# A change to a kernel

A Trainium2 kernel in raw Bass. Each change is traced through the code before it is run; then its result is given, and at the end why.

## The inputs

From the reference program:

~~~python
kernel_name = 'mk_prb_d4_jaxref_r8_d00b11'
~~~

The reference program's inputs, by name, type and shape:

~~~text
L0_attn_x: float32 [1, 1024, 256]
L0_attn_Wqd: float32 [256, 64]
L0_attn_Wqu: float32 [64, 256]
L0_attn_Wqr: float32 [64, 1024]
L0_attn_Wkvd: float32 [256, 64]
L0_attn_Wku: float32 [64, 256]
L0_attn_Wvu: float32 [64, 256]
L0_attn_Wkr: float32 [256, 64]
L0_attn_Wo: float32 [256, 256]
L0_ffn_W_gate: float32 [16, 256]
L0_ffn_W_qkv: float32 [768, 256]
L1_attn_Ws: float32 [256, 32]
L1_attn_Wa: float32 [256, 32]
L1_attn_Wo: float32 [256, 256]
L1_attn_bo: float32 [256]
L1_ffn_SU_ug: float32 [256]
L1_ffn_SU_dp: float32 [1024]
L1_ffn_Wscale_ug: float32 [2048]
L1_ffn_Wscale_dp: float32 [256]
L1_ffn_W_up: float32 [1024, 256]
L1_ffn_W_gate: float32 [1024, 256]
L1_ffn_W_down: float32 [256, 1024]
L2_attn_w_qkv: float32 [768, 256]
L2_attn_w_out: float32 [256, 256]
L2_ffn_gate_w: float32 [8, 256]
L2_ffn_w_gate: float32 [8, 128, 256]
L2_ffn_w_up: float32 [8, 128, 256]
L2_ffn_w_down: float32 [8, 256, 128]
L2_ffn_sh_gate: float32 [256, 256]
L2_ffn_sh_up: float32 [256, 256]
L2_ffn_sh_down: float32 [256, 256]
L2_ffn_se_gate_w: float32 [1, 256]
L3_attn_Wq: float32 [256, 256]
L3_attn_bq: float32 [256]
L3_attn_Wk: float32 [256, 256]
L3_attn_bk: float32 [256]
L3_attn_Wv: float32 [256, 256]
L3_attn_bv: float32 [256]
L3_attn_Wg: float32 [256, 256]
L3_attn_bg: float32 [256]
L3_ffn_w1: float32 [704, 256]
L3_ffn_w2: float32 [704, 256]
L3_ffn_w3: float32 [256, 704]
~~~

## The kernel

This version passes the check below. Parts that the changes do not touch are left out, as marked.

~~~python
from contextlib import ExitStack
import numpy as np
import concourse.bass as bass
from concourse import mybir
F32, F32R, BF16 = mybir.dt.float32, mybir.dt.float32r, mybir.dt.bfloat16
ALU = mybir.AluOpType
ACT = mybir.ActivationFunctionType
AX = mybir.AxisListType.X
P = 128
T, D = 1024, 256
NT, DC = T // P, D // P
HALF = 512
H, HD, RD, LAT = 16, 16, 64, 64
GH = 4
NG = H // GH
HV, VW = HD + 1, 32
RANK = 32
INTER, E, F3 = 1024, 8, 704
FC = INTER // P
# ... lines 20 to 22 left out
Q_PARTS = (0, 0, 0, 1, 1, 2)
K_PARTS = (0, 1, 2, 0, 1, 0)
STACK = len(Q_PARTS) * HD
# ... lines 26 to 48 left out
def is_mla(i):
    return i < 2 * NG and i % 2 == 0
def is_shared(i):
    return i < 2 * NG and i % 2 == 1
# ... lines 53 to 60 stand in the diff
        products += [("rope", ROPE_AT[i, kt], k) for k in range(4)]
    if (i, kt) == (2 * NG - 1, 1):
        products += [("wdn", u) for u in range(FC // 2)]
    return products
def max_window(i, first):
    if i == 1:
        return [(0, kt) for kt in range(KEY_KT, max_end(1))]
# ... lines 68 to 74 left out
        if (i, kt) in window:
# ... lines 76 to 80 left out
    through, n = {}, 0
    for name, count in names:
        n += count
        through[name] = n
    return through
def build(nc, ins, out):
    with ExitStack() as ctx:
# ... lines 88 to 94 left out
        def sem(name):
            return ctx.enter_context(nc.semaphore(name))
# ... lines 97 to 99 left out
        xn = sb("xn", [P, NT, D])
        xnT = sb("xnT", [P, DC, T])
        fT = sb("fT", [P, DC, T])
# ... lines 103 to 105 left out
        Kg = sb("Kg", [P, T], BF16)
# ... lines 107 to 109 left out
        OT = sb("OT", [P, T])
        WA = sb("WA", [P, 7186])
        WB = sb("WB", [P, 4352])
        identf = sb("identf", [P, P])
# ... lines 114 to 121 left out
        ln = sb("ln", [P, 5, NT])
# ... lines 123 to 133 left out
        gam = sb("gam", [P, 12])
# ... lines 135 to 139 left out
        Q1, K1 = over("OT", "Q1", [P, T]), over("Ks", "K1", [P, T])
        up_high, up_low = over("Vh", "up_high", [P, DC, INTER]), over("WB", "up_low", [P, DC, INTER])
        gt_high, gt_low = over("xn", "gt_high", [P, DC, INTER]), over("Ks", "gt_low", [P, DC, INTER], 4 * T)
        xh_high, xh_low = over("xnT", "xh_high", [P, DC, T]), over("fT", "xh_low", [P, DC, T])
# ... lines 144 to 157 left out
        psA = ctx.enter_context(nc.psum_tensor("psA", [P, 2, 2 * HALF], F32))
        psD = ctx.enter_context(nc.psum_tensor("psD", [P, 2, HALF], F32))
        psO = ctx.enter_context(nc.psum_tensor("psO", [P, 2 * HALF], F32))
# ... lines 161 to 174 left out
        w_o0, w_g0, w_qkv0 = part(DC, D), part(DC, H), part(DC, 3 * D)
# ... lines 176 to 185 left out
        w_up, w_dn, ws_dp = part(DC, INTER), part(FC, D), part(D)
        part = carve(Ks[:, 4 * T:])
        w_gt, h256, w_o1, w_sa = part(DC, INTER), part(DC, D), part(DC, D), part(DC, 2 * RANK)
# ... lines 189 to 199 left out
        qk1 = gate[0:2 * RANK, 0, :]
# ... lines 201 to 206 left out
        def split_place(u):
            if u < 2:
                b = (Pr[:, 6 * T:6 * T + 3 * HALF], WA[:, w_qkv0_at:w_qkv0_at + 3 * HALF])[u]
                return (slot(Pr, 2), xnT[:, 1, :])[u], b.bitcast(BF16).rearrange("p (s t) -> p s t", s=3)
            b = 2560 * (u % 3)
            return (Pr[:, b:b + T],
                    Pr[:, b + T:b + 2560].bitcast(BF16).rearrange("p (s t) -> p s t", s=3))
# ... lines 214 to 263 left out
        def maxima(i):
            return i + 1 if i < 2 * NG else (2 * NG + 1 if i == "L1" else i + 2)
        def maxima_of(i):
            return 2 * NG + 1 if i == "L1" else maxima(i)
# ... lines 268 to 274 stand in the diff
            + [("xnT2", DC), ("qk2", 4), ("v2", 2), ("cT", 1)]
            + [(f"att{i}", A_GROUP) for i in GROUPS[2]] + [("oT2", DC), ("gate2", E + DC)]
# ... lines 277 to 284 stand in the diff
                    if nxt is not None and kt == max_end(nxt):
                        names.append((f"mrow{nxt}", 1))
                    g, units = beside(groups, i, kt)
                    for item in beside_products(i, kt):
                        names.append(("".join(map(str, item[:2])), 1))
                    names.append((f"max{g} at {i}.{kt}", len(units)))
                    if kt == 1 and i - 1 in groups:
# ... lines 292 to 298 stand in the diff
        PRE0 = [("lat",), ("kr",), ("nope", 0), ("rope", 0), ("nope", 2), ("rope", 1), ("gq", 0)]
        among = {4: ("qr2",), 23: ("router",), 26: ("v0",), 33: ("nope", 1), 36: ("nope", 3)}
        for k, item in enumerate(first_max):
# ... lines 302 to 304 left out
        DU = numbered(
# ... lines 306 to 312 left out
        def d_place(n):
            banks = [psD[:, 0, :], psD[:, 1, :], psO[:, 0:HALF], psO[:, HALF:2 * HALF]]
            for first, last in WIDE:
                if first < n <= last:
                    k = (n - first - 1) % 4
                    return banks[k], n - 4 if n - 4 > first else (first if k < 2 else 0)
                if last < n <= last + 2:
                    return banks[(n - 1) % 2], last
            return banks[(n - 1) % 2], n - 2
        x_in = [sem(f"x_in{u}") for u in range(NT // 2)]
        consts_in, w0_in, w1_in, w2_in, w3_in, moe_in, w1b_in, w3m_in = (
# ... lines 324 to 330 stand in the diff
        ed_cut, ed_split, hid2_cut, hid2_split = (sem(n) for n in ("ed_cut", "ed_split", "hid2_cut", "hid2_split"))
        x2_cut, x2_split, piece_cut, piece_split = (sem(n) for n in ("x2_cut", "x2_split", "piece_cut", "piece_split"))
        dn_cut, dn_split, hid1_cut, hid1_split = (sem(n) for n in ("dn_cut", "dn_split", "hid1_cut", "hid1_split"))
        parts1_ready, xh_split = sem("parts1_ready"), sem("xh_split")
        up_cut, gt_cut, xh_cut, low1_ready = sem("up_cut"), sem("gt_cut"), sem("xh_cut"), sem("low1_ready")
        ident_in, w0b_in = sem("ident_in"), sem("w0b_in")
        dve_step, pool_step = sem("dve_step"), sem("pool_step")
        v_cleared, rotated, zeros_ready = sem("v_cleared"), sem("rotated"), sem("zeros_ready")
        ln_var, ln_std, xn_ready = sem("ln_var"), sem("ln_std"), sem("xn_ready")
        kr_ready, rope_sum, rope_high, rope_low = sem("kr_ready"), sem("rope_sum"), sem("rope_high"), sem("rope_low")
        nope_low, nope_stored, rope_stored = sem("nope_low"), sem("nope_stored"), sem("rope_stored")
        kr_in, kr2_in, kr_sum = sem("kr_in"), sem("kr2_in"), sem("kr_sum")
        rope_placed, first_rest_in, nope_cut = sem("rope_placed"), sem("first_rest_in"), sem("nope_cut")
        first_in = [sem(f"first_in{n}") for n in range(2)]
        spare_ready, first_sum, qr2_ready = sem("spare_ready"), sem("first_sum"), sem("qr2_ready")
        rt_shift, rt_exp, ksel_ready = sem("rt_shift"), sem("rt_exp"), sem("ksel_ready")
        split_done, late_split_done = sem("split_done"), sem("late_split_done")
        split_stored = [sem(f"split_stored{n}") for n in range(3)]
        mla_in, rest_in = ([sem(f"{s}{n}") for n in range(2)] for s in ("mla_in", "rest_in"))
        shared_in = [sem(f"shared_in{n}") for n in range(2)]
        stack_in = [sem(f"stack_in{n}") for n in range(4)]
        max_ready, mrow_in = sem("max_ready"), sem("mrow_in")
        pv_done, masked = sem("pv_done"), sem("masked")
        butterflies, had_ready, ones1_ready = sem("butterflies"), sem("had_ready"), sem("ones1_ready")
        se_args, se_ready, comb_ready, comb_out = (
            sem(n) for n in ("se_args", "se_ready", "comb_ready", "comb_out"))
        comb_in = [sem(f"comb_in{e}") for e in range(E)]
        high3_ready = sem("high3_ready")
        low3_ready, hid_split = sem("low3_ready"), sem("hid_split")
        w3m_cut, w3m_split = sem("w3m_cut"), sem("w3m_split")
        hid_cut = sem("hid_cut")
        gsum_ready, quantised = sem("gsum_ready"), sem("quantised")
        gated, cum_ready, y3_ready, stored = sem("gated"), sem("cum_ready"), sem("y3_ready"), sem("stored")
# ... lines 364 to 368 left out
        def _(sp):
# ... lines 370 to 400 left out
            halves = [slice(half * HALF, (half + 1) * HALF) for half in range(2)]
# ... lines 402 to 549 left out
        def _(pool):
# ... lines 551 to 574 left out
            pool.tensor_tensor(wq_low[:], WA[:, 2 * DC * P:2 * DC * P + 2 * T], wq_high[:],
                               ALU.subtract).then_inc(q_parts_ready, 1)
            pool.wait_ge(kr_ready, 1)
            pool.tensor_tensor(Kr2[0:RD, :], kr, slot(Kr, 0, RD).bitcast(F32), ALU.subtract).then_inc(kr_ready, 1)
            def rope_add(p):
                pool.wait_ge(d_drained, DU[f"rope{p}"])
                v, b = rope_place(p)
                pool.tensor_tensor(v, v, b, ALU.add).then_inc(rope_sum, 1)
            def rope_rest(p):
                pool.wait_ge(rope_high, p + 1)
                v, b = rope_place(p)
                pool.tensor_tensor(v.bitcast(F32R), v, b, ALU.subtract).then_inc(rope_low, 1)
            def nope_rest(u):
                pool.wait_ge(a_drained, A[f"nope{u}"])
                high_part, v = nope_place(u)
                pool.tensor_tensor(v.bitcast(F32R), v, high_part, ALU.subtract).then_inc(nope_low, 1)
# ... lines 591 to 595 left out
            def split_step(u, k, done=split_done):
# ... lines 597 to 603 left out
                else:
                    pool.tensor_tensor(b[:, 2], v, b[:, 1], ALU.subtract).then_inc(done, 1)
# ... lines 606 to 640 left out
                            pool.wait_ge(w1_in, 16 * N_W1)
                        for step in steps_1[STEPS_AT[kt]:STEPS_AT[kt + 1]]:
                            butterfly(*step)
# ... lines 644 to 653 stand in the diff
            clear_values()
            split(5, A["xnT2"] + 3, done=late_split_done)
            split(6, A["xnT2"] + 4, done=late_split_done)
# ... lines 657 to 666 left out
            for e in range(E):
# ... lines 668 to 670 left out
                pool.wait_ge(a_drained, A["oT2"] + e + 1)
# ... lines 672 to 674 left out
            pool.tensor_tensor(ed_low[:, 0:E // 2], w_ed[:, 0:E // 2], ed_high[0][:], ALU.subtract).then_inc(ed_split, 1)
            pool.wait_ge(w3m_cut, 1)
            pool.tensor_tensor(w3m_low[:], w3m, w3m_high[:], ALU.subtract).then_inc(w3m_split, 1)
            for c in range(DC):
                pool.wait_ge(cum_ready, c + 1)
                pool.wait_ge(d_drained, DU["v3"] + 2 * (c + 1))
                pool.tensor_tensor(slot(Qs, 4 + c), slot(Qs, c), slot(Qs, 6 + c), ALU.mult).then_inc(y3_ready, 1)
        @block.scalar
        def _(act):
            n = [0]
            def take():
                n[0] += 1
                act.wait_ge(a_filled, n[0])
                return psA[:, (n[0] - 1) % 2, :]
            def copy_units(dsts):
# ... lines 690 to 695 stand in the diff
                    act.wait_ge(ln_var, norms[0])
                    s = slice(u * NT // pieces, (u + 1) * NT // pieces)
                    act.activation(ln[:, 1, s], ln[:, 0, s], ACT.Sqrt).then_inc(ln_std, 1)
            norms = [0]
            def value_units():
                for u in range(2):
                    src = take().rearrange("p (j h d) -> p j h d", j=4, h=H)
                    for j in range(4):
                        op = act.activation(Vh_heads(4 * u + j)[:, :, 0:HD], src[:, j], ACT.Copy)
                    op.then_inc(a_drained, 1)
            def attention(groups):
                for i in groups:
                    for kt in range(NT):
                        s = NT * i + kt
# ... lines 710 to 716 stand in the diff
                        q0 = kt * P
                        if kt < NT // 2:
                            for h in range(GH):
                                src = take()
                                act.activation(place[:, h, q0:T], src[:, q0:T], ACT.Exp,
                                               scale=score_scale(i)).then_inc(a_drained, 1)
                        else:
                            for h in range(0, GH, 2):
                                src = take().rearrange("p (h t) -> p h t", h=2)
                                act.activation(place[:, h:h + 2, q0:T], src[:, :, q0 - HALF:HALF], ACT.Exp,
# ... lines 727 to 737 stand in the diff
                    act.dma_start(Qr[MLA_ONE:MLA_ONE + 1, 0:GH * T].bitcast(F32), mrow[:]).then_inc(mrow_in, 16)
                else:
                    o = stack_place(i)
                    act.dma_start(Qs[:].bitcast(BF16)[STACK:STACK + 1, o:o + GH * T], mrowb[:]).then_inc(mrow_in, 16)
            def rope_cut(p):
# ... lines 743 to 751 left out
                act.activation(b.bitcast(F32R), v, ACT.Copy).then_inc(rope_high, 1)
            def nope(u):
# ... lines 754 to 757 left out
                high_part, v = nope_place(u)
                act.activation(v, src, ACT.Copy)
                act.activation(high_part.bitcast(F32R), src, ACT.Copy).then_inc(a_drained, 1)
            def output(i):
                act.wait_ge(pv_done, NT * (i + 1))
                if f"o{i - 1}" in DU:
                    act.wait_ge(d_drained, DU[f"o{i - 1}"])
                if i == GROUPS[2][0]:
                    act.wait_ge(comb_out, 16)
                act.activation(OT[:], psO[:], ACT.Copy).then_inc(o_drained, 1)
# ... lines 768 to 770 left out
            act.activation(wq_high[:], WA[:, 2 * DC * P:2 * DC * P + 2 * T], ACT.Copy).then_inc(wq_high_ready, 1)
            src = take()
            act.activation(lat[:], src, ACT.Copy)
            act.activation(lat_parts[0:LAT, :], src[0:LAT, :], ACT.Copy).then_inc(a_drained, 1)
            src = take()
            act.activation(nope_place(0)[0].bitcast(F32R), src, ACT.Copy).then_inc(nope_cut, 1)
            act.activation(nope_place(0)[1], src, ACT.Copy).then_inc(a_drained, 1)
            act.wait_ge(kr_sum, 1)
            act.activation(slot(Kr, 0, RD), kr, ACT.Copy)
            act.activation(slot(Kr, 1, RD), kr, ACT.Copy).then_inc(kr_ready, 1)
            src = take()
            act.activation(nope_place(2)[0].bitcast(F32R), src, ACT.Copy).then_inc(nope_cut, 1)
            rope_cut(0)
            act.activation(nope_place(2)[1], src, ACT.Copy).then_inc(a_drained, 1)
            rope_cut(1)
            for item in PRE0:
                if item == ("nope", 1) or item == ("nope", 3):
                    nope(item[1])
                elif item[0] == "qr2":
                    act.wait_ge(rope_placed, 2)
                    act.activation(Qr2[0:RD, :], Qr[0:RD, 0:GH * T].bitcast(F32), ACT.Copy).then_inc(qr2_ready, 1)
                elif item[0] == "gq":
                    copy_units([split_place(item[1])[0]])
                elif item[0] == "router":
                    act.activation(rt[:, 0, :], take()[:, 0:NT * H], ACT.Copy).then_inc(a_drained, 1)
# ... lines 796 to 799 left out
            act.activation(rt[:, 2, :], rt[:, 1, :], ACT.Exp).then_inc(rt_exp, 1)
            maxima_row(0)
            act.wait_ge(split_stored[0], 16)
# ... lines 803 to 829 stand in the diff
            for m in range(FC):
                src = take()
                if m >= 2:
                    act.wait_ge(d_drained, DU["pv1"] + 2 * (m - 1))
# ... lines 834 to 837 left out
                else:
                    act.wait_ge(d_filled, DU["pv1"])
                    half = slice(m * FC // 2, (m + 1) * FC // 2)
                    act.activation(dn_high[:, half], w_dn[:, half], ACT.Copy).then_inc(dn_cut, 1)
# ... lines 842 to 865 left out
            act.wait_ge(a_filled, A[f"att{LAST}"])
            for c in range(DC):
                act.activation(x2_high[:, c, :], xnT[:, c, :], ACT.Copy).then_inc(x2_cut, 1)
# ... lines 869 to 871 left out
            for m in range(E + DC):
                src = take()
                if m >= 2:
                    act.wait_ge(d_drained, DU["gsum"] + 2 * (m - 1))
# ... lines 876 to 878 left out
                if m >= DC:
                    act.activation(hid2_high[:, m - DC, :], slot(Qs, m - DC), ACT.Copy).then_inc(hid2_cut, 1)
                if m == E - 1:
                    act.wait_ge(moe_in, 16 * N_MOE)
                    for half in range(2):
                        act.activation(ed_high[half][:], w_ed[:, half * E // 2:(half + 1) * E // 2],
                                       ACT.Copy).then_inc(ed_cut, 1)
            act.wait_ge(w3m_in, 16 * N_W3M)
            act.wait_ge(d_filled, DU["up2"])
            act.activation(w3m_high[:], w3m, ACT.Copy).then_inc(w3m_cut, 1)
            std()
            srcs = []
            for c in range(DC):
                srcs.append(take())
                act.activation(xn_high[:, c, :], srcs[c], ACT.Copy).then_inc(high3_ready, 1)
            for c in range(DC):
                act.activation(xnT[:, c, :], srcs[c], ACT.Copy).then_inc(a_drained, 1)
            act.wait_ge(w3_in, 16 * N_W3)
            for c in range(DC):
                act.activation(slot(Qs, c), take(), ACT.Identity, bias=su[:, DC + c:DC + c + 1]).then_inc(a_drained, 1)
# ... lines 899 to 902 left out
            def cut(m):
# ... lines 904 to 917 left out
        def _(dve):
            n = [0]
            steps = [0]
            def take():
                n[0] += 1
                dve.wait_ge(d_filled, n[0])
                return d_place(n[0])[0]
# ... lines 925 to 938 left out
            def norm(tiles=(0, NT)):
                js, s = range(*tiles), slice(*tiles)
                for j in js:
                    op = dve.bn_aggr(mv[:, j, :], stat[:, j, :])
                link(op)
                dve.tensor_scalar(ln[:, 0, s], mv[:, s, 1], EPS_LN, None, ALU.add).then_inc(ln_var, 1)
                norms[0] += 1
                dve.wait_ge(ln_std, norms[0])
                link(dve.reciprocal(ln[:, 2, s], ln[:, 1, s]))
                link(dve.tensor_tensor(ln[:, 3, s], ln[:, 0, s], ln[:, 2, s], ALU.mult))
                link(dve.tensor_tensor(ln[:, 3, s], ln[:, 3, s], ln[:, 1, s], ALU.add))
                link(dve.tensor_scalar(ln[:, 3, s], ln[:, 3, s], 0.5, None, ALU.mult))
                link(dve.reciprocal(ln[:, 4, s], ln[:, 3, s]))
                for j in js:
                    dve.tensor_scalar(xn[:, j, :], x[:, j, :], mv[:, j, 0:1], ln[:, 4, j:j + 1],
                                      ALU.subtract, ALU.mult).then_inc(xn_ready, 1)
            norms = [0]
            def rope(p):
# ... lines 957 to 960 left out
                elif p == 5:
                    dve.wait_ge(a_drained, A["gq1"])
                for dst, table in zip(rope_place(p), (cos, sin)):
                    for half in range(2):
                        c = slice(half * HALF, (half + 1) * HALF)
                        dve.tensor_tensor(dst[:, c], take(), table[:, c], ALU.mult).then_inc(d_drained, 1)
# ... lines 967 to 974 left out
            def split(u, filled, rows=P):
# ... lines 976 to 981 left out
                dve.tensor_tensor(b[:, 2], v, b[:, 1], ALU.subtract).then_inc(split_done, 1)
# ... lines 983 to 993 left out
            def maxima_rows(dst, rows):
                if max_n[0] > 1:
                    dve.wait_ge(mrow_in, 16 * (max_n[0] - 1))
                src = take()
# ... lines 998 to 1005 stand in the diff
                    cols = slice(g * GH * HD, (g + 1) * GH * HD)
                    shared = is_shared(i)
                    dst = otmp[:] if shared else xn[:, 4 * b:4 * b + 4, cols].rearrange("p j (h d) -> p j h d", h=GH)
                    dve.tensor_tensor(dst, src[:, :, :, 0:HD], rec[:].unsqueeze(3).broadcast_to([P, 4, GH, HD]),
                                      ALU.mult).then_inc(d_drained, 1)
                    dve.wait_ge(d_drained, n[0])
                    if shared:
                        xs = x[:, 4 * b:4 * b + 4, cols].rearrange("p j (h d) -> p j h d", h=GH)
                        link(dve.tensor_tensor(xs, xs, otmp[:], ALU.add))
                    if i == 2 * NG - 1:
                        stats((4 * b, 4 * b + 4))
# ... lines 1017 to 1025 left out
            def magnitudes():
# ... lines 1027 to 1032 left out
                dve.tensor_reduce(gam[0:last, 3:4], w33[0:last, full, :], AX, ALU.add,
                                  apply_absolute_value=True).then_inc(gsum_ready, 1)
            def attention(groups):
                def maxima_row(i):
                    negated_maxima(GH)
                    maxima_rows(mrow if is_mla(i) else mrowb, GH * NT)
# ... lines 1039 to 1044 stand in the diff
                        if nxt is not None and kt == max_end(nxt):
                            maxima_row(nxt)
                        if (i, kt) == (2 * NG - 1, 1):
# ... lines 1048 to 1055 stand in the diff
                        if (i, kt) in ROPE_AT:
                            rope(ROPE_AT[i, kt])
                        row_maxima(beside(groups, i, kt)[1])
                        if kt == 1 and i - 1 in groups:
# ... lines 1060 to 1068 stand in the diff
                dve.tensor_tensor(xs, xs, src, ALU.add).then_inc(d_drained, 1)
            def gated_up(dst, gate_rows, half, scale=None):
                src = take()
                c = slice(half * HALF, (half + 1) * HALF)
                r = gate_rows.shape[0]
                if scale is None:
# ... lines 1075 to 1089 left out
            def query_latent():
                dve.wait_ge(a_drained, A["lat"])
                dve.tensor_tensor(lat_parts[LAT:P, :], lat[0:LAT, :], lat_parts[0:LAT, :],
                                  ALU.subtract).then_inc(q_parts_ready, 1)
# ... lines 1094 to 1101 left out
            def router():
                logits, shifted = (rt[:, k, :].rearrange("p (j h) -> p j h", h=H) for k in range(2))
                small = rt[:, 3, :].rearrange("p (k j) -> p k j", j=NT)
                dve.wait_ge(a_drained, A["router"])
                link(dve.tensor_reduce(small[:, 0], logits, AX, ALU.max))
                top = small[:, 0].unsqueeze(2).broadcast_to([P, NT, H])
                dve.tensor_tensor(shifted, logits, top, ALU.subtract).then_inc(rt_shift, 1)
# ... lines 1109 to 1112 left out
            def gates():
                e_x, ind = (rt[:, k, :].rearrange("p (j h) -> p j h", h=H) for k in (2, 5))
                small = rt[:, 3, :].rearrange("p (k j) -> p k j", j=NT)
                dve.wait_ge(rt_exp, 1)
                link(dve.tensor_reduce(small[:, 2], e_x, AX, ALU.add))
                link(dve.reciprocal(small[:, 3], small[:, 2]))
                link(dve.tensor_copy(sel[:, :, 0, :], ind))
                link(dve.tensor_tensor(sel[:, :, 1, :], ind, small[:, 3].unsqueeze(2).broadcast_to([P, NT, H]), ALU.mult))
            def selected(j):
                by_dim = lambda v: v.rearrange("p (s d h) -> p s d h", s=2, h=H)
                by_head = lambda v: v.rearrange("p (s h d) -> p s h d", s=2, h=H)
                w = sel[:, j].unsqueeze(3).broadcast_to([P, 2, H, HD])
                dve.tensor_tensor(by_dim(kv_tmp).rearrange("p s d h -> p s h d"), by_head(take()), w,
                                  ALU.mult).then_inc(d_drained, 1)
                dve.wait_ge(d_drained, n[0])
                link(dve.tensor_reduce(kvs[:, j], by_dim(kv_tmp), AX, ALU.add))
# ... lines 1129 to 1143 left out
            for item in PRE0:
# ... lines 1145 to 1149 left out
                    key_rope()
                elif item[0] == "router":
                    router()
# ... lines 1153 to 1164 stand in the diff
                dve.tensor_reduce(mx[:, j, part, 0:1], take()[:, 0:w], AX, ALU.max).then_inc(d_drained, 1)
# ... lines 1166 to 1174 stand in the diff
                link(dve.reciprocal(rec[:, 0, 0:1], src[:, D:D + 1]))
                dve.scalar_tensor_tensor(x[:, j, :], src[:, 0:D], rec[:, 0, 0:1], x[:, j, :],
                                         ALU.mult, ALU.add).then_inc(d_drained, 1)
# ... lines 1178 to 1180 left out
            def hidden_low(m):
                dve.wait_ge(hid1_cut, m + 1)
                dve.tensor_tensor(hid1_low[:, m, :], slot(Qs, m), hid1_high[:, m, :], ALU.subtract).then_inc(hid1_split, 1)
            for m in range(FC):
                dve.wait_ge(a_drained, A["s1"] + m + 1)
# ... lines 1186 to 1207 left out
            dve.tensor_copy(lr[:, 0, :], take()[:, 0:NT * NR]).then_inc(d_drained, 1)
# ... lines 1209 to 1229 left out
            dve.tensor_copy(gam[:, 4:8], src[:, 0:4]).then_inc(d_drained, 1)
            for c in range(DC):
                dve.wait_ge(x2_cut, c + 1)
                dve.tensor_tensor(x2_low[:, c, :], xnT[:, c, :], x2_high[:, c, :], ALU.subtract).then_inc(x2_split, 1)
# ... lines 1234 to 1246 left out
            for m in range(E + DC):
# ... lines 1248 to 1257 left out
                if m == E:
                    dve.wait_ge(ed_cut, 2)
                    dve.tensor_tensor(ed_low[:, E // 2:E], w_ed[:, E // 2:E], ed_high[1][:], ALU.subtract).then_inc(ed_split2, 1)
# ... lines 1261 to 1263 left out
            dve.tensor_copy(gam[:, 11:12], gam[:, 10:11]).then_inc(quantised, 1)
# ... lines 1265 to 1276 left out
            for c in range(DC):
                dve.wait_ge(a_drained, A["xnT3"] - DC + c + 1)
                dve.tensor_tensor(xn_low[:, c, :], xnT[:, c, :], xn_high[:, c, :], ALU.subtract).then_inc(low3_ready, 1)
            for c in range(DC):
                dve.wait_ge(a_drained, A["xnT3"] + c + 1)
# ... lines 1282 to 1287 left out
            for c in range(DC):
                dve.wait_ge(a_drained, A["k3"] + c + 1)
# ... lines 1290 to 1292 left out
            def hidden3_low(m):
                r = f3_rows(m)
                dve.wait_ge(hid_cut, m + 1)
                dve.tensor_tensor(slot(hid_low, m, r), slot(Ks, m, r), slot(hid_high, HIGH_PLACES[m], r),
                                  ALU.subtract).then_inc(hid_split, 1)
            for m in range(F3C):
                dve.wait_ge(a_drained, A["g3"] + m + 1)
# ... lines 1300 to 1310 left out
        def _(pe):
            na, nd = [0], [0]
            def a_unit():
                na[0] += 1
                if na[0] > 2:
                    pe.wait_ge(a_drained, na[0] - 2)
                return psA[:, (na[0] - 1) % 2, :]
# ... lines 1318 to 1323 left out
            def at(name_a, name_d):
                assert name_a is None or na[0] == A[name_a], (name_a, na[0])
                assert name_d is None or nd[0] == DU[name_d], (name_d, nd[0])
            def product(dst, terms, start=True, stop=True):
# ... lines 1328 to 1336 stand in the diff
                op.then_inc(a_filled, 1)
            def features_half(weights, rhs, half, chunks=None):
                dst = d_unit()
                c = slice(half * HALF, (half + 1) * HALF)
                terms = [(weights(k), rhs(k, c)) for k in (chunks or range(DC))]
                product(dst[0:terms[0][0].shape[1], :], terms).then_inc(d_filled, 1)
            def normed(k, c):
                return xnT[:, k, c]
            def cols(w, a, b):
                return lambda k: w[:, k, a:b]
            def transposed(src, ready=None):
                for c in range(DC):
                    dst = a_unit()
                    for j in range(NT):
# ... lines 1351 to 1356 stand in the diff
                    dst = a_unit()
                    beside_ = d_unit() if logits is not None and u == 0 else None
                    for j in range(4):
                        op = product(dst[:, j * D:(j + 1) * D],
                                     [(lhsT(k, tile_cols(4 * u + j)), rhs(k)) for k in chunks])
                        if beside_ is not None:
# ... lines 1363 to 1366 left out
                    op.then_inc(a_filled, 1)
# ... lines 1368 to 1385 left out
            def maxima_transpose(i, heads):
                pe.wait_ge(max_ready, maxima_of(i))
                dst = d_unit()
                pe.transpose(dst[0:heads * NT, 0:P], mneg[:, 0:heads, :].rearrange("p h j -> p (h j)"),
                             identf[:]).then_inc(d_filled, 1)
# ... lines 1391 to 1400 left out
            def score_units(i, kt):
                rows = MLA_ONE + 1 if is_mla(i) else STACK + 1
                def one(heads):
# ... lines 1404 to 1413 left out
                    op.then_inc(a_filled, 1)
                step = 1 if kt < NT // 2 else 2
                return [list(range(h, h + step)) for h in range(0, GH, step)], one
            def values_product(i, kt, halves):
                s = NT * i + kt
                pe.wait_ge(masked, s + 1)
                if kt == 0 and i > 0:
                    pe.wait_ge(o_drained, i)
                for half in halves:
                    if kt * P >= (half + 1) * HALF:
                        continue
                    lo, hi = max(kt * P, half * HALF), (half + 1) * HALF
                    last_kt = hi // P - 1
                    for h in range(GH):
                        e = Pr[:, ((s % 2) * GH + h) * T + lo:((s % 2) * GH + h) * T + hi]
                        op = pe.matmul(psO[h * VW:(h + 1) * VW, lo:hi], values(i, kt, h), e,
                                       start=kt == 0, stop=kt == last_kt, tile_position=(0, h * VW),
# ... lines 1431 to 1439 stand in the diff
                    op.then_inc(d_filled, 1)
            def arrived(i):
# ... lines 1442 to 1448 left out
                elif is_shared(i):
                    pe.wait_ge(shared_in[(i // 2) % 2], 16 * SHARED_DMAS * (i // 4 + 1))
                    pe.wait_ge(a_drained, A["gk"])
                else:
                    pe.wait_ge(stack_in[i % 4], 16 * STACK_DMAS)
            def attention(groups):
                if groups[0] > 0:
                    arrived(groups[0])
                    for j, part, h0, nh, w in MAX_UNITS:
# ... lines 1458 to 1463 stand in the diff
                    if is_mla(i):
                        if i == 0:
# ... lines 1466 to 1473 left out
                    for kt in range(NT):
                        if i == 2 * NG - 1 and kt == OUT0_KT:
# ... lines 1476 to 1483 stand in the diff
                        point, points = 0, len(heads) + (0 if behind is None else 1 + (len(heads) > 2))
                        def some_maxima(p):
                            for unit in ahead[p * len(ahead) // points:(p + 1) * len(ahead) // points]:
# ... lines 1487 to 1489 left out
                                if unit[0] == "kv":
# ... lines 1491 to 1515 left out
                        if kt == 1 and i - 1 in groups:
                            output_transposes(i - 1)
# ... lines 1518 to 1525 stand in the diff
                    op = product(dst[:, k * D:(k + 1) * D], terms(tile_cols(2 * u + k)))
                op.then_inc(d_filled, 1)
            def expert_weights_transpose():
                pe.wait_ge(comb_ready, 1)
                dst = a_unit()
# ... lines 1531 to 1533 left out
                op.then_inc(a_filled, 1)
# ... lines 1535 to 1544 left out
            def selected_unit(j):
                product(d_unit(), [(xnT[:, k, tile_cols(j)], w_qkv0[:, k, D:3 * D]) for k in range(DC)]).then_inc(d_filled, 1)
            def shared_key():
# ... lines 1548 to 1552 left out
                op.then_inc(a_filled, 1)
# ... lines 1554 to 1562 left out
            pe.wait_ge(a_drained, A["xnT0"])
            latents = lambda k, c: lat[:, c]
            for item in PRE0:
# ... lines 1566 to 1572 left out
                elif item[0] == "nope":
                    u = item[1]
                    pe.wait_ge(zeros_ready, 1)
                    pe.wait_ge(a_drained, A["lat"])
# ... lines 1577 to 1583 left out
                elif item[0] in ("logits", "router"):
# ... lines 1585 to 1591 left out
                    else:
                        last.then_inc(a_filled, 1)
# ... lines 1594 to 1604 left out
                    j, part, h0, nh, w = item[2]
                    maxima_unit(0, j, h0, nh, w, part)
            maxima_transpose(0, GH)
# ... lines 1608 to 1620 stand in the diff
                op = pe.matmul(dst[:, 0:w], high(Q1[0:3 * RANK, tile_cols(j)]),
                               high(K1[0:3 * RANK, part * HALF:part * HALF + w]),
                               start=True, stop=not diagonal)
# ... lines 1624 to 1632 left out
            for kt in range(NT):
# ... lines 1634 to 1638 left out
                op.then_inc(a_filled, 1)
            at("s1", "mrowL1")
            pe.wait_ge(a_drained, A["s1"])
# ... lines 1642 to 1644 left out
            pe.wait_ge(xh_split, DC)
            pe.wait_ge(low1_ready, 2 * DC)
# ... lines 1647 to 1666 left out
            pe.wait_ge(a_drained, A["xnT2"])
# ... lines 1668 to 1674 left out
            pe.matmul(d_unit()[:, 0:4], onesf[:], gam[:, 0:4], start=True, stop=True).then_inc(d_filled, 1)
            pe.wait_ge(d_drained, DU[f"o{LAST}"])
# ... lines 1677 to 1679 left out
            def weights2(m, g):
                low = egu_low[:, g] if m < E else (sg_low, su_low)[g][:]
# ... lines 1682 to 1727 left out
            cut = lambda k, c: (xn_high, xn_low)[k // DC][:, k % DC, c]
# ... lines 1729 to 1803 left out
~~~

## The check

Each version is built for the chip and then run in the instruction-level simulator with its race detector on. The run must end, and the outputs must be finite and agree with the reference within bounds. A version can fail by a data race, a semaphore race, a deadlock, NaN or inf, wrong values, a read of memory that it has not written, or a refusal by the build. The simulator fills memory that was never written with NaN and refuses most reads of bytes that still belong to an earlier tile.

## Change 1, to the kernel above

~~~diff
--- before.py
+++ after.py
@@ -53,8 +53,9 @@
 def head_group(i):
     return i // 2 if i < 2 * NG else i - 2 * NG
 ROPE_AT = {(0, 0): 2, (0, 1): 3, (1, 5): 4, (2, 0): 5, (3, 5): 6, (4, 0): 7}
-KV_AT = {(0, 0): range(0, NT // 2), (0, 1): range(NT // 2, NT)}
-KEY_KT = 2
+KV_FIRST = range(0, NT // 2)
+KV_AT = {(0, 0): range(NT // 2, NT)}
+KEY_KT = 1
 def beside_products(i, kt):
     products = [("kv", j) for j in KV_AT.get((i, kt), ())]
     if (i, kt) in ROPE_AT:
@@ -268,7 +269,7 @@
         A_GROUP = 4 * GH + 4 * GH // 2
         A = numbered(
             [("xnT0", DC), ("lat", 1), ("nope0", 1), ("nope2", 1), ("gq0", 1), ("router", 1), ("v0", 2), ("nope1", 1),
-             ("nope3", 1), ("half of the first", GH * KEY_KT), ("gk", 1), ("gq1", 1), ("att0", A_GROUP - GH * KEY_KT)]
+             ("nope3", 1), ("half of the first", GH * KEY_KT), ("gq1", 1), ("gk", 1), ("att0", A_GROUP - GH * KEY_KT)]
             + [(f"att{i}", A_GROUP) for i in GROUPS[0][1:-1]]
             + [("half of the last", GH * OUT0_KT), ("oT0", DC), (f"att{2 * NG - 1}", A_GROUP - GH * OUT0_KT)]
             + [("xnT1", DC), ("qk1", 1), ("v1", 2), ("xh", DC), ("s1", NT), ("gate1", FC)]
@@ -277,8 +278,11 @@
             + [("xnT3", DC), ("k3", DC), ("g3", DC), ("sig3", F3C)])
         NMAX = len(MAX_UNITS)
         DOWN0_AT = range(NT // 2, NT)
+        HALF0_KT = 6
         def d_attention(groups):
             names = [(f"max{groups[0]}", NMAX), (f"mrow{groups[0]}", 1)]
+            if groups[0] == 0:
+                names += [(f"kv{j}", 1) for j in KV_FIRST]
             for i in groups:
                 nxt = i + 1 if i + 1 in groups else None
                 for kt in range(NT):
@@ -292,7 +296,9 @@
                         names.append((f"o{i - 1}", 2))
                     if i == 2 * NG - 1 and kt in DOWN0_AT:
                         names.append((f"down0 at {kt}", 1))
-            return names + [(f"o{groups[-1]}", 2)]
+                    if (i, kt) == (2 * NG - 1, HALF0_KT):
+                        names.append((f"half of o{i}", 1))
+            return names + [(f"o{groups[-1]}", 1 if groups[0] == 0 else 2)]
         MAX1 = [(j, part, min(HALF, (j + 1) * P) if part == 0 else (j + 1) * P - HALF)
                 for j in range(NT) for part in range(1 + (j >= NT // 2))]
         first_max = [("max", 0, u) for u in FIRST_MAX]
@@ -324,7 +330,8 @@
             sem(n) for n in ("consts_in", "w0_in", "w1_in", "w2_in", "w3_in", "moe_in", "w1b_in", "w3m_in"))
         a_filled, a_drained, d_filled, d_drained = (
             sem(n) for n in ("a_filled", "a_drained", "d_filled", "d_drained"))
-        o_drained = sem("o_drained")
+        o_drained, half0_out = sem("o_drained"), sem("half0_out")
+        q1_ready, q1_low, k1_ready = sem("q1_ready"), sem("q1_low"), sem("k1_ready")
         wq_high_ready, q_parts_ready = sem("wq_high_ready"), sem("q_parts_ready")
         wsu_in = sem("wsu_in")
         ed_split2 = sem("ed_split2")
@@ -644,10 +651,19 @@
             pool.wait_ge(w1b_in, 16 * N_W1B)
             link(pool.tensor_scalar(h256[:, 0, :], h256[:, 0, :], su[:, 0:1], None, ALU.mult))
             pool.tensor_scalar(h256[:, 1, :], h256[:, 1, :], su[:, 1:2], None, ALU.mult).then_inc(had_ready, 1)
-            for cut, low, w, high_part in ((up_cut, up_low, w_up, up_high), (gt_cut, gt_low, w_gt, gt_high)):
+            def weights_low(cut, low, w, high_part):
                 pool.wait_ge(cut, 1)
                 for c in range(DC):
                     pool.tensor_tensor(low[:, c, :], w[:, c, :], high_part[:, c, :], ALU.subtract).then_inc(low1_ready, 1)
+            weights_low(up_cut, up_low, w_up, up_high)
+            pool.wait_ge(low1_ready, DC)
+            pool.wait_ge(q1_ready, 1)
+            pool.tensor_tensor(Q1[RANK:2 * RANK, :], qk1[0:RANK, :], Q1[0:RANK, :], ALU.subtract).then_inc(q1_low, 1)
+            pool.wait_ge(q1_low, 1)
+            weights_low(gt_cut, gt_low, w_gt, gt_high)
+            for c in range(DC):
+                pool.wait_ge(xh_cut, c + 1)
+                pool.tensor_tensor(xh_low[:, c, :], fT[:, c, :], xh_high[:, c, :], ALU.subtract).then_inc(xh_split, 1)
             pool.wait_ge(dn_cut, 2)
             pool.tensor_tensor(dn_low[:], w_dn, dn_high[:], ALU.subtract).then_inc(dn_split, 1)
             pool.wait_ge(d_filled, DU["up1"])
@@ -690,6 +706,10 @@
                 for dst in dsts:
                     src = take()
                     act.activation(dst, src[0:dst.shape[0], :] if len(dst.shape) == 2 else src, ACT.Copy).then_inc(a_drained, 1)
+            def copy_halves(dst):
+                for half in range(2):
+                    src = take().rearrange("p (c t) -> p c t", c=DC)
+                    act.activation(dst[:, :, half * HALF:(half + 1) * HALF], src, ACT.Copy).then_inc(a_drained, 1)
             def std(pieces=NT // 2):
                 for u in range(pieces):
                     norms[0] += 1
@@ -710,7 +730,7 @@
                         if i == 2 * NG - 1 and kt == OUT0_KT:
                             copy_units([fT[:, c, :] for c in range(DC)])
                         if (i, kt) == (0, KEY_KT):
-                            copy_units([Kg[0:STACK + 1, :], split_place(1)[0]])
+                            copy_units([split_place(1)[0], Kg[0:STACK + 1, :]])
                         if s >= 2:
                             act.wait_ge(pv_done, s - 1)
                         place = Pr[:, (s % 2) * GH * T:(s % 2 + 1) * GH * T].rearrange("p (h t) -> p h t", h=GH)
@@ -727,11 +747,20 @@
                                                scale=score_scale(i)).then_inc(a_drained, 1)
                         if kt == 0 and i > groups[0]:
                             output(i - 1)
+                        if (i, kt) == (2 * NG - 1, HALF0_KT - 1):
+                            act.wait_ge(pv_done, NT * i + NT // 2)
+                            act.wait_ge(d_drained, DU[f"o{i - 1}"])
+                            act.activation(OT[:, 0:HALF], psO[:, 0:HALF], ACT.Copy).then_inc(half0_out, 1)
                         if (i, kt - 1) in ROPE_AT:
                             rope_cut(ROPE_AT[i, kt - 1])
                         if i + 1 in groups and kt == max_end(i + 1):
                             maxima_row(i + 1)
-                output(groups[-1])
+                if groups[0] == 0:
+                    std(1)
+                    act.wait_ge(pv_done, NT * 2 * NG)
+                    act.activation(OT[:, HALF:T], psO[:, HALF:T], ACT.Copy).then_inc(o_drained, 1)
+                else:
+                    output(groups[-1])
             def maxima_row(i):
                 act.wait_ge(d_drained, DU[f"mrow{i}"])
                 if is_mla(i):
@@ -803,27 +832,29 @@
             attention(GROUPS[0])
             act.activation(up_high[:], w_up, ACT.Copy).then_inc(up_cut, 1)
             std(1)
-            copy_units([xnT[:, c, :] for c in range(DC)])
+            copy_halves(xnT)
             src = take()
-            q, k = src[0:RANK, :], src[RANK:2 * RANK, :]
-            act.activation(qk1, src[0:2 * RANK, :], ACT.Copy)
-            act.activation(Q1[0:RANK, :], q, ACT.Copy)
-            act.activation(K1[RANK:2 * RANK, :], k, ACT.Copy)
-            act.activation(K1[0:RANK, :], k, ACT.Copy)
+            q = src[0:RANK, :]
+            act.activation(qk1[0:RANK, :], q, ACT.Copy)
+            act.activation(Q1[0:RANK, :], q, ACT.Copy).then_inc(q1_ready, 1)
+            act.wait_ge(k1_ready, 1)
             act.activation(Q1[2 * RANK:3 * RANK, :], q, ACT.Copy).then_inc(a_drained, 1)
             for u in range(2):
                 src = take().rearrange("p (j d) -> p j d", d=D)
                 act.activation(V1[:, 4 * u:4 * u + 4, 0:D], src, ACT.Copy).then_inc(a_drained, 1)
             act.wait_ge(w1b_in, 16 * N_W1B)
             act.activation(gt_high[:], w_gt, ACT.Copy).then_inc(gt_cut, 1)
+            act.activation(gam[:, 0:1], ln[:, 1, 0:1], ACT.Exp)
+            def cut_transformed(c):
+                act.wait_ge(a_drained, A["xh"] - DC + c + 1)
+                act.activation(xh_high[:, c, :], fT[:, c, :], ACT.Copy).then_inc(xh_cut, 1)
             copy_units([fT[:, c, :] for c in range(DC)])
-            act.wait_ge(a_drained, A["xh"])
-            for c in range(DC):
-                act.activation(xh_high[:, c, :], fT[:, c, :], ACT.Copy).then_inc(xh_cut, 1)
             for kt in range(NT):
                 src = take()
                 act.activation(slot(Pr, kt)[:, kt * P:T], src[:, kt * P:T], ACT.Exp,
                                scale=float(1.0 / np.sqrt(RANK))).then_inc(a_drained, 1)
+            for c in range(DC):
+                cut_transformed(c)
             def cut_hidden(m):
                 act.wait_ge(d_drained, DU["pv1"] + 2 * (m + 1))
                 act.activation(hid1_high[:, m, :], slot(Qs, m), ACT.Copy).then_inc(hid1_cut, 1)
@@ -998,8 +1029,8 @@
                 dst = dst[0:rows, :]
                 dve.tensor_copy(dst.bitcast(F32R) if dst.dtype == F32 else dst,
                                 src[0:rows, 0:P]).then_inc(d_drained, 1)
-            def outputs(i):
-                for b in range(2):
+            def outputs(i, halves=(0, 1)):
+                for b in halves:
                     src = take().rearrange("p (j h v) -> p j h v", j=4, h=GH)
                     link(dve.reciprocal(rec[:], src[:, :, :, HD]))
                     g = head_group(i)
@@ -1039,6 +1070,10 @@
                 if groups[0] > 0:
                     row_maxima(MAX_UNITS)
                 maxima_row(groups[0])
+                if groups[0] == 0:
+                    gates()
+                    for j in KV_FIRST:
+                        selected(j)
                 for i in groups:
                     nxt = i + 1 if i + 1 in groups else None
                     for kt in range(NT):
@@ -1048,8 +1083,6 @@
                             for u in range(FC // 2):
                                 down_weights(u)
                         for j in KV_AT.get((i, kt), ()):
-                            if j == 0:
-                                gates()
                             selected(j)
                             if j == NT - 1:
                                 shared_key_value()
@@ -1060,9 +1093,15 @@
                             outputs(i - 1)
                         if i == 2 * NG - 1 and kt in DOWN0_AT:
                             add_down(kt - DOWN0_AT[0])
+                        if (i, kt) == (2 * NG - 1, HALF0_KT):
+                            outputs(i, (0,))
                 if groups[0] > 0:
                     magnitudes()
-                outputs(groups[-1])
+                    outputs(groups[-1])
+                else:
+                    norm((0, NT // 2))
+                    outputs(groups[-1], (1,))
+                    norm((NT // 2, NT))
             def add_down(u):
                 src = take().rearrange("p (j d) -> p j d", j=2)
                 xs = x[:, 2 * u:2 * u + 2, :]
@@ -1153,12 +1192,15 @@
                 elif item[0] == "max":
                     row_maxima([item[2]])
             attention(GROUPS[0])
-            norm()
             at(f"o{2 * NG - 1}")
             link(dve.memset(K1[3 * RANK:3 * RANK + 1, :].bitcast(F32), 1.0))
             dve.memset(V1[:, :, D:D + 1], 1.0).then_inc(ones1_ready, 1)
-            dve.wait_ge(a_drained, A["qk1"])
-            dve.tensor_tensor(Q1[RANK:2 * RANK, :], qk1[0:RANK, :], Q1[0:RANK, :], ALU.subtract).then_inc(parts1_ready, 1)
+            dve.wait_ge(a_filled, A["qk1"])
+            k = psA[RANK:2 * RANK, (A["qk1"] - 1) % 2, :]
+            dve.tensor_copy(qk1[RANK:2 * RANK, :], k)
+            dve.tensor_copy(K1[RANK:2 * RANK, :], k)
+            dve.tensor_copy(K1[0:RANK, :], k).then_inc(k1_ready, 1)
+            dve.wait_ge(k1_ready, 1)
             dve.tensor_tensor(K1[2 * RANK:3 * RANK, :], qk1[RANK:2 * RANK, :], K1[RANK:2 * RANK, :],
                               ALU.subtract).then_inc(parts1_ready, 1)
             for j, part, w in MAX1:
@@ -1166,9 +1208,6 @@
             negated_maxima(1)
             maxima_rows(mrow, NT)
             at("mrowL1")
-            for c in range(DC):
-                dve.wait_ge(xh_cut, c + 1)
-                dve.tensor_tensor(xh_low[:, c, :], fT[:, c, :], xh_high[:, c, :], ALU.subtract).then_inc(xh_split, 1)
             dve.wait_ge(w1b_in, 16 * N_W1B)
             for j in range(NT):
                 src = take()
@@ -1328,9 +1367,11 @@
                 for k, (lhsT, rhs) in enumerate(terms):
                     op = pe.matmul(dst, lhsT, rhs, start=start and k == 0, stop=stop and k == len(terms) - 1)
                 return op
-            def features(weights, rhs, chunks=None):
+            def features(weights, rhs, chunks=None, ready=None):
                 dst = a_unit()
                 for half in range(2):
+                    if ready is not None:
+                        pe.wait_ge(a_drained, A[ready] - 1 + half)
                     c = slice(half * HALF, (half + 1) * HALF)
                     terms = [(weights(k), rhs(k, c)) for k in (chunks or range(DC))]
                     op = product(dst[0:terms[0][0].shape[1], c], terms)
@@ -1351,6 +1392,15 @@
                         if ready is not None and c == 0:
                             pe.wait_ge(xn_ready, ready + j + 1)
                         op = pe.transpose(dst[:, tile_cols(j)], src[:, j, c * P:(c + 1) * P], identf[:])
+                    op.then_inc(a_filled, 1)
+            def transposed_halves(src, ready):
+                for half in range(2):
+                    dst = a_unit()
+                    for j in range(half * NT // 2, (half + 1) * NT // 2):
+                        pe.wait_ge(xn_ready, ready + j + 1)
+                        for c in range(DC):
+                            at_ = c * HALF + (j % (NT // 2)) * P
+                            op = pe.transpose(dst[:, at_:at_ + P], src[:, j, c * P:(c + 1) * P], identf[:])
                     op.then_inc(a_filled, 1)
             def value_units(lhsT, rhs, chunks, logits=None):
                 for u in range(2):
@@ -1431,9 +1481,12 @@
                                        skip_group_check=True)
                 if 1 in halves:
                     op.then_inc(pv_done, 1)
-            def output_transposes(i):
-                pe.wait_ge(o_drained, i + 1)
-                for b in range(2):
+            def output_transposes(i, halves=(0, 1)):
+                if halves == (0,):
+                    pe.wait_ge(half0_out, 1)
+                else:
+                    pe.wait_ge(o_drained, i + 1)
+                for b in halves:
                     dst = d_unit()
                     for j in range(4):
                         op = pe.transpose(dst[:, tile_cols(j)], OT[:, tile_cols(4 * b + j)], identf[:])
@@ -1458,6 +1511,9 @@
                         maxima_unit(groups[0], j, h0, nh, w, part)
                     maxima_transpose(groups[0], GH)
                     expert_weights_transpose()
+                if groups[0] == 0:
+                    for j in KV_FIRST:
+                        selected_unit(j)
                 behind = None
                 for i in groups:
                     nxt = i + 1 if i + 1 in groups else None
@@ -1476,8 +1532,8 @@
                             pe.wait_ge(d_drained, DU[f"o{2 * NG - 2}"])
                             transposed(xn)
                         if (i, kt) == (0, KEY_KT):
+                            features(cols(w_qkv0, P, 2 * P), normed)
                             shared_key()
-                            features(cols(w_qkv0, P, 2 * P), normed)
                         heads, one = score_units(i, kt)
                         g, ahead = beside(groups, i, kt)
                         ahead = beside_products(i, kt) + ahead
@@ -1518,8 +1574,10 @@
                         if i == 2 * NG - 1 and kt in DOWN0_AT:
                             pe.wait_ge(a_drained, A["oT0"])
                             down(kt - DOWN0_AT[0], lambda t: [(fT[:, k, t], w_o0[:, k, :]) for k in range(DC)])
+                        if (i, kt) == (2 * NG - 1, HALF0_KT):
+                            output_transposes(i, (0,))
                 values_product(*behind, (0, 1))
-                output_transposes(groups[-1])
+                output_transposes(groups[-1], (1,) if groups[0] == 0 else (0, 1))
             def down(u, terms):
                 dst = d_unit()
                 for k in range(2):
@@ -1608,13 +1666,13 @@
             at("nope3", "mrow0")
             attention(GROUPS[0])
             at(f"att{2 * NG - 1}", f"o{2 * NG - 1}")
-            transposed(xn, ready=NT)
-            pe.wait_ge(a_drained, A["xnT1"])
+            transposed_halves(xn, NT)
             pe.wait_ge(w1b_in, 16 * N_W1B)
-            features(cols(w_sa, 0, 2 * RANK), normed)
+            features(cols(w_sa, 0, 2 * RANK), normed, ready="xnT1")
             value_units(normed, lambda k: w_o1[:, k, :], range(DC))
             pe.wait_ge(a_drained, A["qk1"])
-            pe.wait_ge(parts1_ready, 2)
+            pe.wait_ge(q1_low, 1)
+            pe.wait_ge(parts1_ready, 1)
             for j, part, w in MAX1:
                 dst = d_unit()
                 diagonal = part == (j >= NT // 2)
~~~

### Trace

1. Diff in order.
 - KV products: 0..3 move before the loop, 4..7 go to (0,0); KEY_KT goes 2→1.
 - A table: gq1 before gk, "half of the first" = 4 units. D table: kv0..3 after mrow0, "half of o7" at kt 6, final o7 count 1.
 - New semaphores: half0_out, q1_ready, q1_low, k1_ready.
 - Pool: Q1[32:64] low part, and xh_low taken from DVE.
 - ACT: copy_halves, split drain of psO, two std(1), qk1 split with DVE, an Exp into gam[:,0:1], xh cuts after the exps.
 - DVE: outputs by half, norm by half, K1 copies from psA.
 - PE: features(ready), transposed_halves, output_transposes by half, changed waits.

2. A and D numbering. A: at i=0, PE issues 4 one-head units for kt 0, then `features(...)` (gq1), then `shared_key()` (gk). ACT takes `[split_place(1)[0], Kg[0:STACK+1, :]]` in that order. The rest of att0 is A_GROUP-4. The counts agree. D: PE issues kv0..3 after `maxima_transpose(0, GH)`. DVE runs maxima_row(0), gates, selected(0..3). Same order. gates waits rt_exp, which ACT increments before its own maxima_row(0), so no cycle.

3. Does kt=1 deadlock on the shared key? In (0,0), PE issues kv4..7 and rope2 within 4 points, all before kt=1. DVE does selected(7), then shared_key_value. PE at kt=1 therefore asks only for work DVE can finish. shared_key's body is left out. Its position after all selected units matches the old arrangement.

4. Does gq1's copy into xnT[:,1,:] meet a late reader? selected_unit(0..7) and the gq1 features read xnT and w_qkv0, and precede the gq1 fill on PE, where matmuls complete in order. ACT writes only after take(). The split into the w_qkv0 bytes depends on gq1 being drained. rope3 at (0,1) now follows this copy. Rope's product line is left out, as is shared_key's operand.

5. Group 1 maxima now start at kt=1. `arrived` waits shared_in[0] and A["gk"]. ACT waits split_stored[0] before attention, so that split is stored already. The SP order is left out and is not guessed. gk now comes after gq1, so a wait for gk is stronger.

6. PSUM for the first kv units. After a WIDE range, d_place gives `banks[(n - 1) % 2], last` for two units. A kv unit placed there waits until psO's wide units are drained. WIDE's bounds are left out.

7. Half drain of group 7. ACT at kt=5 waits `pv_done` ≥ 56+4 = 60, that is values of kt 0..3. Half 0 ends at last_kt = 512//128-1 = 3, and later kt skip half 0 through `kt * P >= (half + 1) * HALF`. psO bank 0 has no writer while ACT reads it. Old OT columns are released by d_drained o6. PE's value product for kt 3 goes out during kt 4, before anything that waits for half0_out (end of kt 6). No cycle. The final `OT[:, HALF:T]` waits pv_done 64 and makes o_drained 8. PE's half 0 transposes read columns 0..511 only, disjoint.

8. D order at kt=6: down0, then half of o7, on PE, DVE and in the table. x tiles 0..3 have add_down(0) at kt 4 and add_down(1) at kt 5 before their stats at kt 6. Tiles 4..7 get add_down(2), (3) by kt 7, before outputs(7,(1,)). The statistics see complete x.

9. norm by halves against std(1). std(1) takes s = slice(0, 8) although DVE has written ln[:,0,0:4] only. Are columns 4..7 unwritten or racing? The first layer norm left finite values there, and DVE is stopped at `dve.wait_ge(ln_std, norms[0])` during the Sqrt. The second Sqrt rewrites ln[:,1,0:4] with the same values. DVE's reads of them precede its second ln_var increment through links. Two norms, two std calls, one before the pv_done 64 wait and one after up_high: counts agree. The first does not hold up DVE's outputs(7,(1,)), because it needs only norm((0,4)).

10. Does norm write xn under a reader? The oT0 transposes of xn precede oT0's drain, which PE awaits before down0. DVE has consumed those downs before the norm. Ordered.

11. transposed_halves: at_ = c·512+(j%4)·128, last 896+128 = 1024. xn_ready waits run 9..16, in norm order. ACT's rearrange gives [P,2,512] into xnT[:,:,half]. features waits A["xnT1"]-1, then A["xnT1"], so each half is read after it lands. value_units follows both.

12. DVE reads psA[32:64] while ACT reads psA[0:32] of the same two banks. The Trainium skill's page on PSUM says different 32-partition quadrants of one bank may be accessed together; these are quadrants 1 and 0. The slot index (A["qk1"]-1)%2 equals take()'s. Can PE refill it early? ACT's a_drained comes after `act.wait_ge(k1_ready, 1)`, on DVE's last copy. Closed. DVE waits k1_ready itself before reading K1[32:64].

13. Q1/K1 parts: Q1[0:32] and [64:96] by ACT, [32:64] by Pool after q1_ready; K1[0:64] and [64:96] by DVE, row 96 earlier. PE waits a_drained qk1, q1_low and parts1_ready 1, covering all. parts1_ready now reaches 1, and the printed wait is 1. Q1 is OT: PE's last transposes precede the qk1 fill.

14. Is Pool's output at 32 from inputs at 0 legal? Both start on quadrants, operands are SBUF with 32 rows. The skill describes each Q7 core working on its own 16 partitions, and does not say that a quadrant shift of the output is refused. This stays a residual risk.

15. Pool's queue: up low parts, q1, gt low parts, xh low, dn low. ACT gives up_cut, q1_ready, gt_cut, xh_cut (after the exps), dn_cut in that same order. The L1 exps need Q1's low part, which comes before Pool's xh wait. PE waits xh_split after s1. No cycle. xh_high overwrites xnT after A["xh"] is drained, later than before. fT is overwritten in place after each cut.

16. `gam[:, 0:1]` gets Exp of a standard deviation, finite at this scale. Its next printed use is in the later gsum, whose magnitudes DVE writes after taking results that depend on later ACT work. Whether column 0 is filled over all rows is left out.

17. Every count and order printed closes. The riskiest new access is DVE's read of psA beside ACT, closed by the quadrant split and `act.wait_ge(k1_ready, 1)`. Residual risks are Pool's partition shift and unseen SP or WIDE lines. The forecast is a pass.

Verdict before the run: it passes the check (chance of passing: 77 in 100).

### Result

The version passed the check.

## Why change 1 passed

A near version failed with a data race:

~~~text
RaceCondition: Single-core race (core 0)
WRITE(xh_high_62) without proper synchronization with prior op READ(xnT) which is PE instruction #1958, but this WRITE is only synchronized with PE instructions through #1956.
Prior Instruction I-6652 :  PE Matmult wait:S[a_drained]>=212 out=[dt.float32@psA_set+1024:[[2048, 128], [1, 512]]] in=[dt.float32@xnT_set:[[2048, 128], [1, 512]], dt.float32@Ks_set+6272:[[8192, 128], [1, 128]]] start_tensor_calc=True stop_tensor_calc=False tile_size=(128, 128) tile_position=(0, 0) 
[cut]
~~~

From that version to this one:

~~~diff
--- before.py
+++ after.py
@@ -662,4 +662,7 @@
             pool.wait_ge(q1_low, 1)
             weights_low(gt_cut, gt_low, w_gt, gt_high)
+            for c in range(DC):
+                pool.wait_ge(xh_cut, c + 1)
+                pool.tensor_tensor(xh_low[:, c, :], fT[:, c, :], xh_high[:, c, :], ALU.subtract).then_inc(xh_split, 1)
             pool.wait_ge(dn_cut, 2)
             pool.tensor_tensor(dn_low[:], w_dn, dn_high[:], ALU.subtract).then_inc(dn_split, 1)
@@ -846,12 +849,11 @@
                 act.wait_ge(a_drained, A["xh"] - DC + c + 1)
                 act.activation(xh_high[:, c, :], fT[:, c, :], ACT.Copy).then_inc(xh_cut, 1)
-            copy_units([fT[:, 0, :]])
-            cut_transformed(0)
-            copy_units([fT[:, 1, :]])
+            copy_units([fT[:, c, :] for c in range(DC)])
             for kt in range(NT):
                 src = take()
                 act.activation(slot(Pr, kt)[:, kt * P:T], src[:, kt * P:T], ACT.Exp,
                                scale=float(1.0 / np.sqrt(RANK))).then_inc(a_drained, 1)
-            cut_transformed(1)
+            for c in range(DC):
+                cut_transformed(c)
             def cut_hidden(m):
                 act.wait_ge(d_drained, DU["pv1"] + 2 * (m + 1))
@@ -1207,7 +1209,4 @@
             maxima_rows(mrow, NT)
             at("mrowL1")
-            for c in range(DC):
-                dve.wait_ge(xh_cut, c + 1)
-                dve.tensor_tensor(xh_low[:, c, :], fT[:, c, :], xh_high[:, c, :], ALU.subtract).then_inc(xh_split, 1)
             dve.wait_ge(w1b_in, 16 * N_W1B)
             for j in range(NT):
~~~

The weak place is `xh_high`, laid over `xnT`: `over("xnT", "xh_high", [P, DC, T])`. The near version ran `copy_units([fT[:, 0, :]])` and then `cut_transformed(0)`, so ACT overwrote chunk 0 of `xnT` once the first transform unit was filled and copied. The second unit still reads chunk 0.

The message fits this. The PE read has `out` at `psA_set+1024`, the second psA slot. Its operand is `xnT_set` at offset 0, 512 columns wide, with `start_tensor_calc=True stop_tensor_calc=False`. That is likely term k=0, half 0 of the second unit; its lines are left out. The write was ordered through PE #1956 and the read is #1958.

In this version `copy_units([fT[:, c, :] for c in range(DC)])` takes both units first. `take()` does `act.wait_ge(a_filled, n[0])`, and the second unit's fill comes from its last matmul. The Trainium skill's TensorE page says matmuls complete in program order, so every read of `xnT` for both units has ended. Only after that and the eight exps does `cut_transformed(c)` write.

The deciding rule comes from the code and the message: bytes under an overlay may be rewritten only after the last product that reads any chunk of them, and a wait inside `cut_transformed` on `a_drained` for chunk c alone does not cover that.

The trace in hindsight. The forecast was right. Step 15 touched the deciding place, "xh_high overwrites xnT after A["xh"] is drained", but did not say that the second transform unit reads chunk 0 or that taking both units first protects it. Step 17 ranked DVE's psA read as riskiest instead. Steps 3, 4, 5, 6 and 16 leaned partly on left-out lines. For the check, the pass settles Pool's partition shift in step 14 and the doubts over WIDE, SP order and `gam`; a chip run of them is not run.

To carry over. When a cut or copy into an overlay is moved earlier or split by chunk, find the last product that reads any chunk of the bytes beneath, and check that the writer waits for that product's fill, not for the unit with the same index.
